# A change to a kernel

A Trainium2 kernel in Tile. Each change is traced through the code before it is run; then its result is given, and at the end why.

## The inputs

The reference program's inputs, by name, type and shape:

~~~text
x: float32 [16, 128, 128]
ctx_1024: float32 [16, 128, 128]
g_xattn: float32 [4]
g_ffn: float32 [4]
L0_xattn_W_proj: float32 [128, 128]
L0_xattn_b_proj: float32 [128]
L0_ffn_Wg: float32 [128, 8]
L0_ffn_W1: float32 [8, 128, 256]
L0_ffn_W2: float32 [8, 128, 256]
L0_ffn_W3: float32 [8, 256, 128]
L1_xattn_gamma_x: float32 [128]
L1_xattn_beta_x: float32 [128]
L1_xattn_gamma_l: float32 [128]
L1_xattn_beta_l: float32 [128]
L1_xattn_Wq: float32 [128, 512]
L1_xattn_Wkv: float32 [128, 1024]
L1_xattn_Wo: float32 [512, 128]
L1_ffn_router_w: float32 [16, 128]
L1_ffn_router_bias: float32 [16]
L1_ffn_up_proj: float32 [16, 128, 64]
L1_ffn_gate_proj: float32 [16, 128, 64]
L1_ffn_down_proj: float32 [16, 64, 128]
L1_ffn_sh_gate: float32 [128, 128]
L1_ffn_sh_up: float32 [128, 128]
L1_ffn_sh_down: float32 [128, 128]
L2_xattn_W_q: float32 [128, 128]
L2_xattn_b_q: float32 [128]
L2_xattn_W_k: float32 [128, 128]
L2_xattn_b_k: float32 [128]
L2_xattn_W_v: float32 [128, 128]
L2_xattn_b_v: float32 [128]
L2_xattn_W_out: float32 [128, 128]
L2_xattn_b_out: float32 [128]
L2_ffn_W_r: float32 [128, 128]
L2_ffn_W_k: float32 [128, 128]
L2_ffn_W_v: float32 [128, 128]
L2_ffn_mu_r: float32 [128]
L2_ffn_mu_k: float32 [128]
L3_xattn_Wq: float32 [128, 128]
L3_xattn_bq: float32 [128]
L3_xattn_Wk: float32 [128, 128]
L3_xattn_bk: float32 [128]
L3_xattn_Wv: float32 [128, 128]
L3_xattn_bv: float32 [128]
L3_xattn_Wo: float32 [128, 128]
L3_xattn_bo: float32 [128]
L3_ffn_Wr: float32 [8, 128]
L3_ffn_W1: float32 [8, 512, 128]
L3_ffn_b1: float32 [8, 512]
L3_ffn_W2: float32 [8, 128, 512]
L3_ffn_b2: float32 [8, 128]
~~~

## The kernel

This version passes the check below. Parts that the changes do not touch are left out, as marked.

~~~python
from contextlib import ExitStack
from functools import partial
import numpy as np
import concourse.bass as bass
import concourse.tile as tile
from concourse import mybir
from concourse.masks import make_identity
from concourse._compat import with_exitstack
F32 = mybir.dt.float32
FR = mybir.dt.float32r
BF = mybir.dt.bfloat16
F16 = mybir.dt.float16
# ... lines 13 to 16 left out
DRAM = bass.MemoryType.DRAM
P = 128
B = 16
G = 4
NG = B // G
N = G * P
EPS = 1e-5
BIG = 1e30
# ... lines 25 to 46 left out
SPLIT = {
# ... lines 48 to 53 left out
def flamingo_kernel(ctx: ExitStack, tc: tile.TileContext, x_in, ctx_in, const, cols, rows, mats,
                    split2, split3, split4, ffn0, ffn3, fixed, out):
    nc = tc.nc
    keep = ctx.enter_context(tc.tile_pool(name="keep", bufs=1))
    small = ctx.enter_context(tc.tile_pool(name="small", bufs=3))
    grp = ctx.enter_context(tc.tile_pool(name="grp", bufs=2))
    psum = ctx.enter_context(tc.tile_pool(name="psum", bufs=6, space=PSUM))
    dram = ctx.enter_context(tc.tile_pool(name="dram", bufs=1, space=DRAM))
    def s_tile(name, dtype=F32):
        return psum.tile([P, N], dtype, tag="s", name=name)
    def y_tile(name):
        return psum.tile([P, N], F32, tag="y", name=name, bufs=1)
    def c_tile(name, dtype=F32):
        return psum.tile([P, N], dtype, tag="c", name=name, bufs=1)
    def flat(ap):
        return ap.rearrange("p a b -> p (a b)")
    def by(ap, n):
        return ap.rearrange("p (a b) -> p a b", a=n)
    def over(ap, axis, n):
        shape = list(ap.shape)
        shape.insert(axis, n)
        return ap.unsqueeze(axis).to_broadcast(shape)
    def mm3(dst, lhsT, rhs, start=True, stop=True):
        nc.tensor.matmul(dst, lhsT=lhsT[0], rhs=rhs[0], start=start, stop=False)
        nc.tensor.matmul(dst, lhsT=lhsT[1], rhs=rhs[0], start=False, stop=False)
        nc.tensor.matmul(dst, lhsT=lhsT[0], rhs=rhs[1], start=False, stop=stop)
    def part(pair, *at):
        return tuple(t[at] for t in pair)
    def cols_of(pair, at, n):
        return part(pair, slice(None), slice(at, at + n))
    def pair_of(pool, tag, name, shape=(P, N), bufs=None):
        return tuple(pool.tile(list(shape), FR, tag=f"{tag}{i}", name=f"{name}_{i}", bufs=bufs)
                     for i in "HL")
    def split_sb(pair, src, copy, rest):
        copy(pair[0], src)
        rest.tensor_sub(pair[1], src, pair[0].bitcast(F32))
        return pair
    def split_ps(pair, src):
        nc.scalar.copy(pair[0], src)
        nc.vector.tensor_sub(pair[1], src, pair[0].bitcast(F32))
        return pair
    x_t = []
    for g in range(NG):
        x_t.append(keep.tile([P, G, P], F32, tag=f"x{g}", name=f"x{g}"))
# ... lines 98 to 103 left out
    def context(g, name):
        c = grp.tile([P, G, P], F32, tag="c", name=f"c_{name}")
        nc.sync.dma_start(c, tokens_of(ctx_in, g))
        return c
# ... lines 108 to 110 left out
    def col(name, i=0):
        at = COLS[name][0] + i
        return cols_sb[:, at : at + 1]
    def row(name):
        at, n = ROWS[name]
        return rows_sb[:, at : at + n]
# ... lines 117 to 119 left out
    def loads(pool, src, n, name):
        pair = pair_of(pool, name, name, (P, n))
        def piece(at):
            w = min(n - at, N)
            raw = grp.tile([P, N], F32, tag="raw", name=f"raw_{name}_{at}")[:, :w]
            nc.sync.dma_start(raw, src[:, at : at + w])
            split_sb(cols_of(pair, at, w), raw, nc.scalar.copy, nc.gpsimd)
        return pair, [partial(piece, at) for at in range(0, n, N)]
    def loads_experts(pool, src, name):
        got = [loads(pool, src[e], src.shape[2], f"{name}{e}") for e in range(8)]
        return [p for p, _ in got], [x for _, work in got for x in work]
    def named(layer, pair):
        layout = SPLIT[layer][0]
        def get(name, at=0, n=None):
            first, full = layout[name]
            return cols_of(pair, first + at, full if n is None else n)
        return get
    def do(*works):
        order = []
        for k, work in enumerate(works):
            pieces, a, b = work if isinstance(work, tuple) else (work, 0, 1)
            order += [(a + (b - a) * (i + 0.5) / len(pieces), k, i, piece)
                      for i, piece in enumerate(pieces)]
        for *_, piece in sorted(order, key=lambda o: o[:3]):
            piece()
    def in_turn(pairs, lag):
        got, out = {}, []
# ... lines 147 to 159 left out
    first_context = context(0, "0_0")
# ... lines 161 to 187 left out
    for layer, name in ((0, "b_proj"), (4, "b_out2"), (6, "b_o3")):
        gated[layer] = keep.tile([P, P], F32, tag=f"gb{layer}", name=f"gb{layer}")
# ... lines 190 to 198 left out
    def halves(ap):
        return ap.rearrange("p (h r d) -> p r d h", h=8, r=2)
    def layernorm(src, name, by_half=False):
# ... lines 202 to 208 left out
        nc.vector.tensor_scalar(rstd, mv[:, :, 1], EPS, None, ALU.add)
        nc.gpsimd.tensor_tensor(rstd, rstd, power, ALU.pow)
        z = grp.tile([P, G, P], F32, tag="z", name=f"z_{name}")
        for b in range(G):
            dst, at = z[:, b, :], src[:, b, :]
            if by_half:
                dst, at = dst.rearrange("p (r d h) -> p r d h", h=8, r=2), halves(at)
            nc.vector.tensor_scalar(
                dst, at, mv[:, b, 0:1], rstd[:, b : b + 1], ALU.subtract, ALU.mult)
        return z
    def transposed(src, name, tile_of=c_tile):
        pt = tile_of(f"pt_{name}")
        for b in range(G):
            nc.tensor.transpose(pt[:, b * P : b * P + P], src[:, b, :], ident)
        return pt
    def normed_T(g, name, by_half=False):
        return transposed(layernorm(x_t[g], name, by_half), name)
    def normed_parts(pool, g, name, keep_full, bufs=None):
        pt = normed_T(g, name)
        full = None
        if keep_full:
            full = pool.tile([P, N], F32, tag="zT", name=f"zT_{name}", bufs=1)
            nc.scalar.copy(full, pt)
        return split_ps(pair_of(pool, "z", f"z_{name}", bufs=bufs), pt), full
    def add_bias(layer, g):
        nc.gpsimd.tensor_add(x_t[g], x_t[g], over(gated[layer], 1, G))
    def residual(layer, dst, src):
        nc.vector.scalar_tensor_tensor(dst, src, gate(layer), dst, ALU.mult, ALU.add)
    Q_PARTS = ((0, 3, 0, 1), (3, 2, 0, 1), (5, 1, 0, 1))
    K_PARTS = ((0, 3, 0, 0), (3, 2, 1, 0), (5, 1, 2, 0))
    def three_parts(rest, src, dst, sub):
        nc.scalar.copy(dst(0), src)
# ... lines 241 to 252 stand in the diff
                    tensor=store.tensor,
                    offset=store.offset + first * P * N + half * 64 * N,
                    ap=[[step * P * N, n], [8 * N, 8], [1, 8 * N]])
                at = 64 * half + 8 * i
# ... lines 257 to 262 stand in the diff
            self.strips, self.v, self.mx, self.y, self.po = [], {}, {}, {}, {}
            for i in range(2):
                qs = pool.tile([P, 8, N], BF, tag=f"qs{i}", name=f"qs{layer}_{i}", bufs=1)
                ks = pool.tile([P, 8, N], BF, tag=f"ks{i}", name=f"ks{layer}_{i}", bufs=1)
                for r in range(2):
# ... lines 268 to 280 stand in the diff
            if windowed:
                nc.tensor.matmul(by(s, 4), lhsT=ident_b, rhs=over(window, 1, 4),
                                 start=True, stop=False)
            at = slice(64 * r, 64 * r + rows)
            a, c = self.strips[g % 2] if queries_first else self.strips[g % 2][::-1]
# ... lines 286 to 290 left out
        def maxima(self, g):
            name = f"{self.layer}_{g}"
            def one(b, i, r):
                if (b, i, r) == (0, 0, 0):
                    self.mx[g] = self.pool.tile([P, 2, 8, G], F32, tag="mx", name=f"mx_{name}")
                s = self.products(g, b, i, r, 48, True, "s")
                nc.vector.tensor_reduce(
                    self.mx[g][:, r, 4 * i : 4 * i + 4, b], by(s, 4), AX.X, ALU.max)
            def store():
                mx = self.mx.pop(g).rearrange("p r h b -> p r (h b)")
                m3 = self.pool.tile([P, 2, 3, 8 * G], BF, tag="m3", name=f"m3_{name}")
                rest = self.pool.tile([P, 2, 8 * G], F32, tag="m_rest", name=f"mr_{name}")
                nc.vector.tensor_scalar(m3[:, :, 0, :], mx, -1.0, None, ALU.mult)
                nc.vector.scalar_tensor_tensor(
                    rest, mx, -1.0, m3[:, :, 0, :], ALU.mult, ALU.subtract)
                nc.vector.tensor_copy(m3[:, :, 1, :], rest)
                nc.vector.tensor_sub(m3[:, :, 2, :], rest, m3[:, :, 1, :])
                pt = c_tile(f"ptm_{name}", BF)
                for r in range(2):
                    nc.tensor.transpose(
                        pt[:96, r * P : r * P + P], m3[:, r].rearrange("p a h -> p (a h)"), ident_b)
                mT = self.pool.tile([96, 2, P], BF, tag="mT", name=f"mT_{name}", bufs=1)
                nc.vector.tensor_copy(mT, by(pt[:96, : 2 * P], 2))
                kept = dram.tile([2, 96, P], BF, tag=f"m_{name}", name=f"md_{name}")
# ... lines 315 to 321 left out
        def attend(self, g, pool_share=1):
# ... lines 323 to 332 left out
            def second(b, i, r, parts):
                name = f"{self.layer}_{g}_{b}"
                if (i, r) == (0, 0):
                    self.po[g, b] = s_tile(f"po_{name}")
# ... lines 337 to 350 left out
                nc.vector.tensor_reduce(
                    y3, po[:, :, 0:24].rearrange("p h (a d) -> p h d a", a=3), AX.X, ALU.add)
                nc.vector.tensor_mul(
                    self.y[g][:, b, :].rearrange("p (h d) -> p h d", d=8), y3, over(rec, 2, 8))
            return in_turn([(partial(first, b, i, r), partial(second, b, i, r))
                            for b in range(G) for i in range(2) for r in range(2)], 2)
        def finish(self, g):
# ... lines 358 to 364 stand in the diff
                    at = slice(b * P, b * P + P)
                    nc.tensor.matmul(po[:, at], lhsT=yT[:, at], rhs=self.w_out,
                                     start=True, stop=True)
                residual(self.layer, x_t[g], by(po, G))
            return [one]
    def top2(l, n_experts, given_probs, rev, name):
        shape = [P, G, n_experts]
        w = small.tile([P, 16, G], F32, tag="w", name=f"w_{name}")
        picked, best = [], []
        for i in range(2):
            m = small.tile([P, G], F32, tag=f"m{i}", name=f"m_{name}_{i}")
            nc.vector.tensor_reduce(m, l, AX.X, ALU.max)
            eq = small.tile(shape, F32, tag=f"eq{i}", name=f"eq_{name}_{i}")
            nc.vector.tensor_tensor(eq, l, over(m, 2, n_experts), ALU.is_ge)
            nc.vector.tensor_mul(eq, eq, over(rev, 1, G))
            rm = small.tile([P, G], F32, tag="rm", name=f"rm_{name}_{i}")
            nc.vector.tensor_reduce(rm, eq, AX.X, ALU.max)
            one = small.tile(shape, F32, tag=f"one{i}", name=f"one_{name}_{i}")
            nc.vector.tensor_tensor(one, eq, over(rm, 2, n_experts), ALU.is_equal)
            picked.append(one)
            best.append(m)
            if i == 0:
                rest = small.tile(shape, F32, tag="rest", name=f"rest_{name}")
                nc.vector.scalar_tensor_tensor(rest, one, -BIG, l, ALU.mult, ALU.add)
                l = rest
# ... lines 390 to 408 left out
    def router(zT, weights, n_experts, name):
        po = by(c_tile(f"lg_{name}")[:, : G * n_experts], G)
# ... lines 411 to 414 left out
    def stored_weights(pool, w, n_experts, name):
        n = n_experts * G
        pt = c_tile(f"ptw_{name}")[:n, :P]
        nc.tensor.transpose(pt, flat(w)[:, :n], ident)
        wT = pool.tile([n, P], F32, tag="wT", name=f"wT_{name}")
        nc.vector.tensor_copy(wT, pt)
        store = dram.tile([n_experts, G, P], F32, tag=f"w_{name}", name=f"wd_{name}")
        nc.sync.dma_start(store.rearrange("e b t -> (e b) t"), wT)
        return store.rearrange("e b t -> e (b t)")
    def from_channels(pool, layer, g, py):
        yT = pool.tile([P, G, P], F32, tag="yT", name=f"yT_{layer}_{g}", bufs=1)
        nc.scalar.copy(flat(yT), py)
        residual(layer, x_t[g], by(transposed(yT, f"y_{layer}_{g}"), G))
    def glu(pool, z, w_silu, w_lin, pw, name):
        u = s_tile(f"u_{name}")
        mm3(u, w_silu, z)
        v = s_tile(f"v_{name}")
        mm3(v, w_lin, z)
        a = pool.tile([P, N], F32, tag="silu", name=f"silu_{name}", bufs=2)
        nc.scalar.activation(a, u, AF.Tanh, scale=0.5)
        nc.vector.scalar_tensor_tensor(a, a, 1.0, u, ALU.add, ALU.mult)
        h = pool.tile([P, N], F32, tag="h", name=f"h_{name}", bufs=2)
        if pw is None:
            nc.vector.scalar_tensor_tensor(h, a, 0.5, v, ALU.mult, ALU.mult)
# ... lines 439 to 463 stand in the diff
        def begin(self, g):
            def normed():
                self.got[g] = normed_parts(self.pool, g, f"1_{g}", True)
            def routed():
                z, zT = self.got[g]
                l = small.tile([P, G, 8], F32, tag="l", name=f"l1_{g}")
                nc.vector.tensor_copy(l, router(zT, mat("wg"), 8, f"1_{g}"))
                w = top2(l, 8, False, const_of("rev8"), f"1_{g}")
                self.got[g] = z, stored_weights(self.pool, w, 8, f"1_{g}")
            return [normed, routed]
        def experts(self, g):
            z_pw = [None, None, None]
            def up(e, c):
                if (e, c) == (0, 0):
                    z_pw[:] = *self.got.pop(g), None
# ... lines 479 to 485 stand in the diff
            def down(e, c, h):
                mm3(self.got[g], cols_of(self.w[e], 512 + c * P, P), h,
                    start=(e == 0 and c == 0), stop=(e == 7 and c == 1))
            return in_turn([(partial(up, e, c), partial(down, e, c))
                            for e in range(8) for c in range(2)], 2)
        def finish(self, g):
            return [lambda: from_channels(self.pool, 1, g, self.got.pop(g))]
    class Layer2:
        def __init__(self, pool, w):
            self.pool, self.w, self.got = pool, w, {}
            self.pool2 = None
        def begin(self, g):
            def normed(kind):
                if kind == "x":
                    z = layernorm(context(g, f"2_{g}"), f"2c_{g}")
                else:
                    z = layernorm(layernorm(x_t[g], f"2_{g}"), f"2l_{g}")
                pt = transposed(z, f"2{kind}_{g}")
                n = self.pool.tile([P, N], F32, tag="kf", name=f"n{kind}_{g}", bufs=1)
                nc.vector.tensor_scalar(
                    n, pt, col(f"gamma_{kind}"), col(f"beta_{kind}"), ALU.mult, ALU.add)
                self.got[g, kind] = split_sb(
                    pair_of(self.pool, f"n{kind}", f"n{kind}s_{g}", bufs=2 if kind == "x" else 1),
                    n, nc.scalar.copy, nc.gpsimd)
            return [partial(normed, "x"), partial(normed, "l")]
        def values(self, g, c):
            def one(b):
                if b == 0:
                    self.got[g, c // 2, "v"] = self.pool.tile(
                        [P, G, 2, 4, 65], F32, tag="v", name=f"v2_{g}_{c}", bufs=2)
                    nc.gpsimd.memset(self.got[g, c // 2, "v"][:, :, :, :, 64:65], 1.0)
                s = s_tile(f"v_{g}_{c}_{b}")
                for i, kind in enumerate("xl"):
                    mm3(s[:, i * 256 : i * 256 + 256],
                        cols_of(self.got[g, kind], b * P, P), self.w("wv1", c * P, 256))
                nc.scalar.copy(self.got[g, c // 2, "v"][:, b, :, :, 0:64],
                               s.rearrange("p (i h d) -> p i h d", i=2, d=64))
            return [partial(one, b) for b in range(G)]
        def project(self, g, c):
            pool, name = self.pool, f"{g}_{c}"
            def queries():
                s = s_tile(f"q2_{name}")
                mm3(s, self.w("wq1", c * P, P), self.got[g, "l"])
                self.got[g, c, "q"] = split_ps(pair_of(pool, "q", f"q2s_{name}"), s)
# ... lines 530 to 547 left out
        def attend(self, g, c):
# ... lines 549 to 603 left out
        def out(self, g, half):
            def one(b2):
                y = self.got[g, half, "y"]
                name = f"{g}_{half}_{b2}"
                pt = s_tile(f"pty2_{name}")
# ... lines 609 to 613 left out
                yT = self.pool.tile([P, N], F32, tag="k_rot", name=f"yT2_{name}", bufs=1)
# ... lines 615 to 623 left out
    class Layer3:
        def __init__(self, pool, w):
            self.pool, self.w, self.got = pool, w, {}
        def begin(self, g):
            def normed():
                self.got[g] = normed_parts(self.pool, g, f"3_{g}", True)
            def routed():
                z, zT = self.got[g]
                l = small.tile([P, G, 16], F32, tag="l16", name=f"l3_{g}")
                nc.vector.tensor_add(
                    l, router(zT, mat("router"), 16, f"3_{g}"), over(row("router_bias"), 1, G))
                w = top2(l, 16, False, const_of("rev16"), f"3_{g}")
                self.got[g] = z, stored_weights(self.pool, w, 16, f"3_{g}")
            return [normed, routed]
        def experts(self, g):
            pool, w = self.pool, self.w
            got = []
            def up(e):
                if e < 0:
                    got[:] = self.got.pop(g)
# ... lines 644 to 646 left out
                pw = pool.tile([P, N], F32, tag="pw", name=f"pw3_{g}_{e}", bufs=3)
                for i in range(2):
                    nc.sync.dma_start(
                        pw[64 * i : 64 * i + 64],
                        stored[2 * e + i : 2 * e + i + 1].to_broadcast([64, N]))
                return glu(pool, z, w("gate", e * P, P), w("up", e * P, P), pw, f"3_{g}_{e}")
            def down(e, h):
                mm3(self.got[g], w("sh_down") if e < 0 else w("down", e * P, P), h,
                    start=(e < 0), stop=(e == 7))
            return in_turn([(partial(up, e), partial(down, e)) for e in range(-1, 8)], 2)
        def finish(self, g):
            return [lambda: from_channels(self.pool, 3, g, self.got.pop(g))]
    class Layer4(Attend16):
# ... lines 660 to 691 stand in the diff
        def begin(self, g):
            def one():
                zT = self.got[g] = self.pool.tile([P, N], F32, tag="zT", name=f"zT5_{g}")
                nc.scalar.copy(zT, normed_T(g, f"5_{g}"))
            return [one]
        def mix(self, g):
            def one():
                pool, zT = self.pool, by(self.got.pop(g), G)
                mixed = []
                for i, name in enumerate(("mu_r", "mu_k")):
                    m = pool.tile([P, G, P], F32, tag=f"mix{i}", name=f"mix_{g}_{i}")
                    nc.gpsimd.memset(m[:, :, 0:1], 0.0)
                    nc.vector.tensor_scalar(
                        m[:, :, 1:P], zT[:, :, 0 : P - 1], one_mu[:, i : i + 1], None, ALU.mult)
                    nc.vector.scalar_tensor_tensor(m, zT, col(name), m, ALU.mult, ALU.add)
                    mixed.append(m)
                pr = s_tile(f"r5_{g}")
# ... lines 709 to 713 left out
                pk = s_tile(f"k5_{g}")
# ... lines 715 to 718 left out
                pv = s_tile(f"v5_{g}")
                for b in range(G):
                    at = slice(b * P, b * P + P)
                    nc.tensor.matmul(pv[:, at], lhsT=k[:, at], rhs=mat("w_v"), start=True, stop=True)
                nc.vector.scalar_tensor_tensor(r, r, 1.0, by(pv, G), ALU.add, ALU.mult)
                nc.vector.scalar_tensor_tensor(x_t[g], r, half_gate5, x_t[g], ALU.mult, ALU.add)
# ... lines 725 to 731 stand in the diff
            self.shut = pool.tile([P, P], F32, tag="shut", name="shut")
        @staticmethod
# ... lines 734 to 754 stand in the diff
                z, _ = normed_parts(pool2, g, f"6_{g}", False)
                add_bias(6, g)
                s = c_tile(f"q6_{g}")
# ... lines 758 to 775 stand in the diff
                nc.scalar.mul(flat(self.mean[:, g * G : (g + 1) * G, :]), pm, 1.0 / P)
            return [one]
        def choose(self):
# ... lines 779 to 786 stand in the diff
                eq = pool.tile([P, P], F32, tag="teq", name=f"teq_{i}")
                nc.vector.scalar_tensor_tensor(
                    eq, left, m, const_of("revlag"), ALU.is_ge, ALU.mult)
                rm = small.tile([P, 1], F32, tag="trm", name=f"trm_{i}")
# ... lines 791 to 803 stand in the diff
                nc.vector.tensor_reduce(m, a, AX.X, ALU.max)
                nc.vector.tensor_sub(a, a, over(m, 2, P))
                nc.scalar.activation(a, a, AF.Exp)
                den = small.tile([P, G], F32, tag="ad", name=f"ad_{g}")
                nc.vector.tensor_reduce(den, a, AX.X, ALU.add)
                nc.vector.reciprocal(den, den)
# ... lines 810 to 825 stand in the diff
                    at = slice(b * P, b * P + P)
                    nc.tensor.matmul(po[:, at], lhsT=aT[:, at], rhs=mat("wo3"),
                                     start=True, stop=True)
                residual(6, x_t[g], by(po, G))
            return [one, two]
    class Layer7:
        def __init__(self, pool, w):
            self.pool, self.w, self.got, self.acc = pool, w, {}, {}
        def begin(self, g):
            def normed():
                self.got[g] = normed_parts(self.pool, g, f"7_{g}", True)
            def routed():
                z, zT = self.got[g]
                po = router(zT, mat("wr3"), 8, f"7_{g}")
                m = small.tile([P, G], F32, tag="m7", name=f"m7_{g}")
                nc.vector.tensor_reduce(m, po, AX.X, ALU.max)
                l = small.tile([P, G, 8], F32, tag="l", name=f"l7_{g}")
                nc.vector.tensor_sub(l, po, over(m, 2, 8))
                nc.scalar.activation(l, l, AF.Exp)
                den = small.tile([P, G], F32, tag="d7", name=f"d7_{g}")
                nc.vector.tensor_reduce(den, l, AX.X, ALU.add)
                nc.vector.reciprocal(den, den)
                nc.vector.tensor_mul(l, l, over(den, 2, 8))
                w = top2(l, 8, True, const_of("rev8"), f"7_{g}")
                self.got[g] = z, stored_weights(self.pool, w, 8, f"7_{g}")
            return [normed, routed]
        def experts(self, g):
            pool, got = self.pool, {}
            def up(e, c):
                if (e, c) == (0, 0):
                    got["z"], got["stored"] = self.got.pop(g)
# ... lines 857 to 859 left out
                mm3(s, cols_of(self.w[e], c * P, P), got["z"])
                h = pool.tile([P, N], F32, tag="h", name=f"h_{name}", bufs=4)
                nc.scalar.activation(h, s, AF.Gelu, bias=col("b1", 4 * e + c))
                return split_sb(
                    pair_of(pool, "h", f"hs_{name}", bufs=5), h,
                    nc.scalar.copy if c % 2 else nc.vector.tensor_copy,
                    nc.gpsimd if c % 2 else nc.vector)
            def down(e, c, h):
                if c == 0:
                    pw = got["pw"] = pool.tile([P, N], F32, tag="pw", name=f"pw7_{g}_{e}", bufs=2)
                    nc.sync.dma_start(pw, got["stored"][e : e + 1].to_broadcast([P, N]))
                    got["py"] = (s_tile if e % 2 else y_tile)(f"py7_{g}_{e}")
                mm3(got["py"], cols_of(self.w[e], 512 + c * P, P), h, start=(c == 0), stop=(c == 3))
# ... lines 873 to 876 left out
                nc.vector.scalar_tensor_tensor(
                    y, got["py"], col("b2", e), got["pw"], ALU.add, ALU.mult)
# ... lines 879 to 882 left out
        def finish(self, g):
            def one():
                residual(7, x_t[g], by(transposed(self.acc.pop(g), f"y7_{g}"), G))
                nc.sync.dma_start(tokens_of(out, g), x_t[g])
            return [one]
    def open_pool(name, bufs=2, side="left"):
        return tc.alloc_tile_pool(name=name, bufs=bufs, side=side, reuse_waits="tile")
    w4pool = open_pool("w4", 1)
# ... lines 891 to 910 stand in the diff
    a.release()
    w2pool = open_pool("w2", 1, side="right")
    a = open_pool("a2", side="right")
    w2, work2 = loads(w2pool, split2, SPLIT[2][1], "w2_")
    l2 = Layer2(a, named(2, w2))
    do(e[2][9:] + l1.finish(2) + e[3] + l1.finish(3), (work2, 0.1, 0.5), (l2.begin(0), 0.6, 0.7),
       (l2.values(0, 0) + l2.project(0, 0), 0.8, 1))
    f.release()
    w1pool.release()
    w3pool = open_pool("w3", 1)
    f = open_pool("f3")
    b2 = open_pool("b2", side="right")
    l2.pool2 = b2
    w3, work3 = loads(w3pool, split3, SPLIT[3][1], "w3_")
    l3 = Layer3(f, named(3, w3))
    e = [l3.experts(g) for g in range(NG)]
    for g in range(NG):
        more = g < NG - 1
        units = l2.attended(g)
        before = [] if g == 0 else e[g - 1] + l3.finish(g - 1)
        do((units, 0, 18),
           (l2.project(g, 1), 1, 3.5), (l2.values(g, 2), 5, 9), (l2.project(g, 2), 5, 7.5),
           (l2.project(g, 3), 9, 11.5), (l2.out(g, 0), 10.5, 12.5),
           (l2.begin(g + 1) if more else [], 12, 13),
           (l2.project(g + 1, 0) if more else [], 14.5, 17),
           (l2.values(g + 1, 0) if more else [], 14, 18),
           (l3.begin(g - 1) if g else [], 0, 1), (before, 3, 18),
           (work3 if g == 0 else [], 0, 18))
        do(l2.out(g, 1))
    b2.release()
    a.release()
# ... lines 942 to 980 stand in the diff
        if g < NG - 1:
# ... lines 982 to 988 stand in the diff
    half = 32
    inv = (1.0 / np.float32(10000.0) ** (np.arange(0, 64, 2, dtype=np.float32) / np.float32(64)))
    theta = np.arange(P, dtype=np.float32)[None, :] * inv.astype(np.float32)[:, None]
# ... lines 992 to 1001 left out
def _fixed():
    rows = np.ones((5, 8, N), np.float32)
    rows[0] = SHIFT
    return rows.astype(mybir.dt.np(BF))
def _packed(inputs):
    a = {k: np.asarray(v) for k, v in inputs.items()}
    cat = np.concatenate
    def by_rows(w):
        return w.reshape(-1, P, w.shape[1]).transpose(1, 0, 2).reshape(P, -1)
    def by_half(w):
        return w.reshape(8, 2, 8, -1).transpose(1, 2, 0, 3).reshape(P, -1)
    wk = a["L1_xattn_Wkv"][:, :512]
    rot = wk.reshape(P, 8, 2, 32)[:, :, ::-1].reshape(P, 512)
    cols = {
        "gamma_x": a["L1_xattn_gamma_x"], "beta_x": a["L1_xattn_beta_x"],
        "gamma_l": a["L1_xattn_gamma_l"], "beta_l": a["L1_xattn_beta_l"],
        "b_q2": by_half(a["L2_xattn_b_q"]), "b_k2": by_half(a["L2_xattn_b_k"]),
        "mu_r": a["L2_ffn_mu_r"], "mu_k": a["L2_ffn_mu_k"],
        "b_q3": a["L3_xattn_bq"], "b_k3": a["L3_xattn_bk"],
        "b1": a["L3_ffn_b1"].reshape(32, P).T, "b2": a["L3_ffn_b2"].T,
    }
    rows = {
        "g_xattn": a["g_xattn"], "g_ffn": a["g_ffn"], "b_proj": a["L0_xattn_b_proj"],
        "b_out2": a["L2_xattn_b_out"], "b_v2": a["L2_xattn_b_v"], "b_v3": a["L3_xattn_bv"],
        "b_o3": a["L3_xattn_bo"], "router_bias": a["L1_ffn_router_bias"],
    }
    mats = {
        "wproj": a["L0_xattn_W_proj"].T, "wg": a["L0_ffn_Wg"],
        "wq1": a["L1_xattn_Wq"], "wk1": wk, "wkrot1": rot, "wv1": a["L1_xattn_Wkv"][:, 512:],
        "wo1": by_rows(a["L1_xattn_Wo"]),
        "router": a["L1_ffn_router_w"].T,
        "up": a["L1_ffn_up_proj"].transpose(1, 0, 2).reshape(P, 1024),
        "gate": a["L1_ffn_gate_proj"].transpose(1, 0, 2).reshape(P, 1024),
# ... lines 1035 to 1045 stand in the diff
        a["L0_ffn_W1"], a["L0_ffn_W2"],
        a["L0_ffn_W3"].reshape(8, 2, P, P).transpose(0, 2, 1, 3).reshape(8, P, 256),
    ], axis=2)
# ... lines 1049 to 1059 left out
    for i, (layout, _) in SPLIT.items():
        out[f"split{i}"] = cat([mats[n] for n in layout], axis=1)
    return {**out, "ffn0": ffn0, "ffn3": ffn3, "fixed": _fixed()}
def kernel(**inputs):
# ... lines 1064 to 1067 left out
    for name, a in _packed(inputs).items():
        a = np.ascontiguousarray(a)
        arrays[f"in_{name}_dram"] = a
        args.append(nc.dram_tensor(
            f"in_{name}_dram", a.shape, mybir.dt.from_np(a.dtype), kind="ExternalInput").ap())
    args.append(nc.dram_tensor("out_0_dram", (B, P, P), F32, kind="ExternalOutput").ap())
# ... lines 1074 to 1077 left out
~~~

## The check

Each version is built for the chip and then run in the instruction-level simulator with its race detector on. The run must end, and the outputs must be finite and agree with the reference within bounds. A version can fail by a data race, a semaphore race, a deadlock, NaN or inf, wrong values, a read of memory that it has not written, or a refusal by the build. The simulator fills memory that was never written with NaN and refuses most reads of bytes that still belong to an earlier tile. Tile gives a tile its slot at its first write; tiles of one tag take their slots in the order in which the code first writes them, while other ready work may be reordered; a deadlock over slots is found when the kernel is built.

## Change 1, to the kernel above

~~~diff
--- before.py
+++ after.py
@@ -241,12 +241,14 @@
         sub(rest, src, dst(0))
         nc.vector.tensor_copy(dst(1), rest)
         nc.gpsimd.tensor_sub(dst(2), rest, dst(1))
-    def to_strips(pool, src, strips, products, name):
+    def to_parts(pool, src, name):
         parts = pool.tile([P, 3, N], BF, tag="parts", name=f"parts_{name}", bufs=1)
         rest = pool.tile([P, N], F32, tag="rest", name=f"rest_{name}", bufs=1)
         three_parts(rest, src, lambda i: parts[:, i, :], nc.vector.tensor_sub)
         store = dram.tile([3, P, N], BF, tag=f"parts_{name}", name=f"partsd_{name}")
         nc.sync.dma_start(store.rearrange("a p t -> p a t"), parts)
+        return store
+    def to_strips(store, strips, products):
         for half in range(2):
             for i, n, first, step in products:
                 src_ap = bass.AP(
@@ -257,6 +259,55 @@
                 nc.sync.dma_start(flat(strips[at : at + 8 * n]), src_ap)
     def heads(ap):
         return ap.rearrange("p b (h d) -> p b h d", d=8)
+    kept = {}
+    def store_values(pool, layer, g, src):
+        name = f"{layer}_{g}"
+        v = pool.tile([P, G, 16, 25], BF, tag="vp", name=f"vp{name}", bufs=1)
+        nc.gpsimd.memset(v[:, :, :, 24:25], 1.0)
+        rest = pool.tile([P, G, P], F32, tag="rest", name=f"rest_v{name}", bufs=1)
+        three_parts(heads(rest), heads(src), lambda i: v[:, :, :, 8 * i : 8 * i + 8],
+                    nc.gpsimd.tensor_sub)
+        store = kept["v", layer, g] = dram.tile(
+            [P, G, 16, 25], BF, tag=f"v_{name}", name=f"vd{name}")
+        nc.sync.dma_start(store, v)
+    def store_tile(pool, name, shape, src_of):
+        t = pool.tile(shape, F32, tag="out", name=f"out_{name}", bufs=1)
+        src_of(t)
+        store = dram.tile(shape, F32, tag=f"out_{name}", name=f"outd_{name}")
+        nc.sync.dma_start(store, t)
+        return store
+    def context_sides(pool, g):
+        got = {}
+        def layer0():
+            c = first_context if g == 0 else context(g, f"0_{g}")
+            cp = grp.tile([P, G, P], F32, tag="z", name=f"c0p_{g}")
+            for b in range(G):
+                nc.vector.tensor_copy(
+                    cp[:, b, :].rearrange("p (r d h) -> p r d h", h=8, r=2), halves(c[:, b, :]))
+            pt = transposed(cp, f"c0_{g}")
+            kept["k", 0, g] = to_parts(pool, pt, f"k0_{g}")
+            got["c"] = split_ps(pair_of(pool, "cT", f"cT_{g}", bufs=1), pt)
+            store_values(pool, 0, g, c)
+        def keys(name, to, bias):
+            s = s_tile(f"{to}_{g}")
+            mm3(s, w4(name), got["c"])
+            return lambda t: nc.scalar.activation(t, s, AF.Identity, bias=col(bias))
+        def values(name, to, bias):
+            s = s_tile(f"{to}_{g}")
+            for b in range(G):
+                mm3(s[:, b * P : b * P + P], cols_of(got["c"], b * P, P), w4(name))
+            return lambda t: nc.vector.tensor_add(t, by(s, G), over(row(bias), 1, G))
+        def layer4():
+            k = pool.tile([P, N], F32, tag="kq", name=f"k4s_{g}", bufs=1)
+            keys("wk2", "k4", "b_k2")(k)
+            kept["k", 4, g] = to_parts(pool, k, f"k4_{g}")
+            v = pool.tile([P, G, P], F32, tag="kq", name=f"v4s_{g}", bufs=1)
+            values("wv2", "v4", "b_v2")(v)
+            store_values(pool, 4, g, v)
+        def layer6():
+            kept["k", 6, g] = store_tile(pool, f"k6_{g}", [P, N], keys("wk3", "k6", "b_k3"))
+            kept["v", 6, g] = store_tile(pool, f"v6_{g}", [P, G, P], values("wv3", "v6", "b_v3"))
+        return [layer0, layer4, layer6]
     class Attend16:
         def __init__(self, pool, layer, w_out):
             self.pool, self.layer, self.w_out = pool, layer, w_out
@@ -268,13 +319,14 @@
                     nc.sync.dma_start(qs[64 * r + 51 : 64 * r + 52], fixed[0:1])
                     nc.sync.dma_start(ks[64 * r + 48 : 64 * r + 52], fixed[1:5])
                 self.strips.append((qs, ks))
-        def values(self, g, src):
-            v = self.pool.tile([P, G, 16, 25], BF, tag="v", name=f"v{self.layer}_{g}")
-            nc.gpsimd.memset(v[:, :, :, 24:25], 1.0)
-            rest = self.pool.tile([P, G, P], F32, tag="rest", name=f"rest_v{self.layer}_{g}", bufs=1)
-            three_parts(heads(rest), heads(src), lambda i: v[:, :, :, 8 * i : 8 * i + 8],
-                        nc.gpsimd.tensor_sub)
-            self.v[g] = v
+        def load(self, g):
+            def one():
+                qs, ks = self.strips[g % 2]
+                to_strips(kept.pop(("k", self.layer, g)), ks, K_PARTS)
+                to_strips(kept.pop(("q", self.layer, g)), qs, Q_PARTS)
+                self.v[g] = self.pool.tile([P, G, 16, 25], BF, tag="v", name=f"v{self.layer}_{g}")
+                nc.sync.dma_start(self.v[g], kept.pop(("v", self.layer, g)))
+            return [one]
         def products(self, g, b, i, r, rows, queries_first, name):
             s = s_tile(f"{name}_{self.layer}_{g}_{b}_{i}_{r}")
             windowed = self.layer == 0
@@ -358,7 +410,7 @@
             def one():
                 name = f"{self.layer}_{g}"
                 pt = transposed(self.y.pop(g), f"y_{name}")
-                yT = self.pool.tile([P, N], F32, tag="yT", name=f"yT_{name}", bufs=1)
+                yT = self.pool.tile([P, N], F32, tag="kq", name=f"yT_{name}", bufs=1)
                 nc.scalar.copy(yT, pt)
                 po = c_tile(f"po2_{name}")
                 for b in range(G):
@@ -439,25 +491,13 @@
         else:
             nc.vector.tensor_mul(h, v, pw)
             nc.vector.tensor_mul(h, h, a)
-        return split_sb(pair_of(pool, "h", f"hs_{name}", bufs=4), h, nc.scalar.copy, nc.gpsimd)
+        return split_sb(pair_of(pool, "h", f"hs_{name}", bufs=3), h, nc.scalar.copy, nc.gpsimd)
     class Layer0(Attend16):
-        def begin(self, g):
-            got = {}
-            def keys():
-                got["c"] = c = first_context if g == 0 else context(g, f"0_{g}")
-                cp = grp.tile([P, G, P], F32, tag="z", name=f"c0p_{g}")
-                for b in range(G):
-                    nc.vector.tensor_copy(
-                        cp[:, b, :].rearrange("p (r d h) -> p r d h", h=8, r=2), halves(c[:, b, :]))
-                to_strips(self.pool, transposed(cp, f"c0_{g}"), self.strips[g % 2][1], K_PARTS,
-                          f"k0_{g}")
-            def queries():
-                to_strips(self.pool, normed_T(g, f"0_{g}", True), self.strips[g % 2][0], Q_PARTS,
-                          f"q0_{g}")
-            def values():
-                self.values(g, got["c"])
+        def queries(self, g):
+            def one():
+                kept["q", 0, g] = to_parts(self.pool, normed_T(g, f"0_{g}", True), f"q0_{g}")
                 add_bias(0, g)
-            return [keys, queries, values]
+            return [one]
     class Layer1:
         def __init__(self, pool, w):
             self.pool, self.w, self.got = pool, w, {}
@@ -479,7 +519,7 @@
                     self.got[g] = y_tile(f"py1_{g}")
                 z, stored, _ = z_pw
                 if c == 0:
-                    z_pw[2] = self.pool.tile([P, N], F32, tag="pw", name=f"pw1_{g}_{e}", bufs=2)
+                    z_pw[2] = self.pool.tile([P, N], F32, tag="pw", name=f"pw1_{g}_{e}", bufs=3)
                     nc.sync.dma_start(z_pw[2], stored[e : e + 1].to_broadcast([P, N]))
                 return glu(self.pool, z, cols_of(self.w[e], c * P, P),
                            cols_of(self.w[e], 256 + c * P, P), z_pw[2], f"1_{g}_{e}_{c}")
@@ -660,32 +700,17 @@
         def __init__(self, pool, w, w_out):
             super().__init__(pool, 4, w_out)
             self.w = w
-        def begin(self, g):
-            pool, w, got = self.pool, self.w, {}
-            def keys():
-                c = got["c"] = split_ps(pair_of(pool, "z", f"cT4_{g}", bufs=1),
-                                        transposed(context(g, f"4_{g}"), f"c4_{g}"))
-                s = c_tile(f"k4_{g}")
-                mm3(s, w("wk2"), c)
-                k = pool.tile([P, N], F32, tag="kq", name=f"k4s_{g}", bufs=1)
-                nc.scalar.activation(k, s, AF.Identity, bias=col("b_k2"))
-                to_strips(pool, k, self.strips[g % 2][1], K_PARTS, f"k4_{g}")
-            def values():
-                s = c_tile(f"v4_{g}")
-                for b in range(G):
-                    mm3(s[:, b * P : b * P + P], cols_of(got["c"], b * P, P), w("wv2"))
-                vf = pool.tile([P, G, P], F32, tag="yT", name=f"vf4_{g}", bufs=1)
-                nc.vector.tensor_add(vf, by(s, G), over(row("b_v2"), 1, G))
-                self.values(g, vf)
-            def queries():
+        def queries(self, g):
+            pool = self.pool
+            def one():
                 z, _ = normed_parts(pool, g, f"4_{g}", False, 1)
                 add_bias(4, g)
                 s = c_tile(f"q4_{g}")
-                mm3(s, w("wq2"), z)
+                mm3(s, self.w("wq2"), z)
                 q = pool.tile([P, N], F32, tag="kq", name=f"q4s_{g}", bufs=1)
                 nc.scalar.activation(q, s, AF.Identity, bias=col("b_q2"))
-                to_strips(pool, q, self.strips[g % 2][0], Q_PARTS, f"q4_{g}")
-            return [keys, values, queries]
+                kept["q", 4, g] = to_parts(pool, q, f"q4_{g}")
+            return [one]
     class Layer5:
         def __init__(self, pool):
             self.pool, self.got = pool, {}
@@ -725,7 +750,7 @@
             return [one]
     class Layer6:
         def __init__(self, pool, pool2, w):
-            self.pool, self.pool2, self.w, self.v, self.got = pool, pool2, w, [], {}
+            self.pool, self.pool2, self.w, self.got = pool, pool2, w, {}
             self.scores = dram.tile([B, P, 2 * P], F32, tag="scores", name="scores")
             self.lags = dram.tile([B, P, P], F32, tag="lags", name="lags")
             self.mean = pool.tile([P, B, P], F32, tag="mean", name="mean")
@@ -734,21 +759,6 @@
         def skewed(t, g, pitch, per_batch):
             return bass.AP(tensor=t.tensor, offset=t.offset + g * G * per_batch,
                            ap=[[pitch, P], [per_batch, G], [1, P]])
-        def begin(self, g):
-            pool, pool2, w = self.pool, self.pool2, self.w
-            def context_side():
-                c = split_ps(pair_of(pool2, "z", f"cT6_{g}"),
-                             transposed(context(g, f"6_{g}"), f"c6_{g}"))
-                s = c_tile(f"v6_{g}")
-                for b in range(G):
-                    mm3(s[:, b * P : b * P + P], cols_of(c, b * P, P), w("wv3"))
-                self.v.append(pool.tile([P, G, P], F32, tag=f"v{g}", name=f"v6s_{g}"))
-                nc.vector.tensor_add(self.v[g], by(s, G), over(row("b_v3"), 1, G))
-                s = c_tile(f"k6_{g}")
-                mm3(s, w("wk3"), c)
-                kT = self.got[g] = pool2.tile([P, N], F32, tag="kT", name=f"kT6_{g}")
-                nc.scalar.activation(kT, s, AF.Identity, bias=col("b_k3"))
-            return [context_side]
         def score(self, g):
             pool2 = self.pool2
             def one():
@@ -758,18 +768,19 @@
                 mm3(s, self.w("wq3"), z)
                 qT = pool2.tile([P, N], F32, tag="qT", name=f"qT6_{g}")
                 nc.scalar.activation(qT, s, AF.Identity, bias=col("b_q3"))
-                kT = self.got.pop(g)
+                kT = pool2.tile([P, N], F32, tag="kT", name=f"kT6_{g}")
+                nc.sync.dma_start(kT, kept.pop(("k", 6, g)))
                 ps = c_tile(f"s6_{g}")
                 for b in range(G):
                     at = slice(b * P, b * P + P)
                     nc.tensor.matmul(ps[:, at], lhsT=qT[:, at], rhs=kT[:, at], start=True, stop=True)
-                s = pool2.tile([P, G, P], F32, tag="s", name=f"s6s_{g}")
+                s = pool2.tile([P, G, P], F32, tag="mix0", name=f"s6s_{g}")
                 nc.vector.tensor_copy(s, by(ps, G))
                 for r in range(2):
                     nc.sync.dma_start(
                         self.scores[g * G : (g + 1) * G, :, r * P : r * P + P].rearrange(
                             "b i t -> i b t"), s)
-                d = pool2.tile([P, G, P], F32, tag="d", name=f"d6_{g}")
+                d = pool2.tile([P, G, P], F32, tag="mix1", name=f"d6_{g}")
                 nc.sync.dma_start(d, self.skewed(self.scores, g, 2 * P + 1, 2 * P * P))
                 pm = c_tile(f"m6_{g}")
                 nc.tensor.matmul(pm, lhsT=ones, rhs=flat(d), start=True, stop=True)
@@ -779,8 +790,6 @@
             pool = self.pool
             left = pool.tile([P, P], F32, tag="left", name="left")
             nc.vector.tensor_reduce(left, self.mean.rearrange("p b u -> p u b"), AX.X, ALU.add)
-            chosen = pool.tile([P, P], F32, tag="chosen", name="chosen")
-            nc.vector.memset(chosen, 0.0)
             for i in range(5):
                 m = small.tile([P, 1], F32, tag="tm", name=f"tm_{i}")
                 nc.vector.tensor_reduce(m, left, AX.X, ALU.max)
@@ -791,13 +800,12 @@
                 nc.vector.tensor_reduce(rm, eq, AX.X, ALU.max)
                 one = pool.tile([P, P], F32, tag="tone", name=f"tone_{i}")
                 nc.vector.tensor_scalar(one, eq, rm, None, ALU.is_equal)
-                nc.vector.tensor_add(chosen, chosen, one)
                 nc.vector.scalar_tensor_tensor(left, one, -BIG, left, ALU.mult, ALU.add)
-            nc.vector.tensor_scalar(self.shut, chosen, -1.0, BIG, ALU.add, ALU.mult)
+            nc.vector.tensor_scalar(
+                self.shut, left, -BIG / 2, -BIG, ALU.is_ge, ALU.mult)
         def weigh(self, g):
-            pool2 = self.pool2
             def one():
-                a = pool2.tile([P, G, P], F32, tag="s", name=f"a6_{g}")
+                a = self.pool2.tile([P, G, P], F32, tag="s", name=f"a6_{g}")
                 nc.vector.tensor_add(
                     a, self.mean[:, g * G : (g + 1) * G, :], over(self.shut, 1, G))
                 m = small.tile([P, G], F32, tag="am", name=f"am_{g}")
@@ -810,16 +818,18 @@
                 nc.vector.tensor_mul(a, a, over(den, 2, P))
                 nc.sync.dma_start(
                     self.lags[g * G : (g + 1) * G].rearrange("b i t -> i b t"), a)
-                mix = pool2.tile([P, G, P], F32, tag="d", name=f"mix6_{g}")
+                mix = self.pool2.tile([P, G, P], F32, tag="d", name=f"mix6_{g}")
                 nc.sync.dma_start(mix, self.skewed(self.lags, g, P - 1, P * P))
-                self.got[g] = mix
+                v = self.pool2.tile([P, G, P], F32, tag="kT", name=f"v6_{g}")
+                nc.sync.dma_start(v, kept.pop(("v", 6, g)))
+                self.got[g] = mix, v
             def two():
-                mix = self.got.pop(g)
+                mix, v = self.got.pop(g)
                 pa = s_tile(f"pa6_{g}")
                 for b in range(G):
-                    nc.tensor.matmul(pa[:, b * P : b * P + P], lhsT=self.v[g][:, b, :],
+                    nc.tensor.matmul(pa[:, b * P : b * P + P], lhsT=v[:, b, :],
                                      rhs=mix[:, b, :], start=True, stop=True)
-                aT = pool2.tile([P, N], F32, tag="qT", name=f"aT6_{g}")
+                aT = self.pool2.tile([P, N], F32, tag="qT", name=f"aT6_{g}")
                 nc.scalar.copy(aT, pa)
                 po = s_tile(f"po6_{g}")
                 for b in range(G):
@@ -891,20 +901,24 @@
     w1pool = open_pool("w1", 1)
     f = open_pool("f1")
     a = open_pool("a0", side="right")
+    w4, work4 = loads(w4pool, split4, SPLIT[4][1], "w4_")
+    w4 = named(4, w4)
     l0 = Layer0(a, 0, mat("wproj"))
-    do(l0.begin(0))
+    c = [context_sides(a, g) for g in range(NG)]
+    do(c[0][:1] + l0.queries(0) + l0.load(0))
     other_loads()
     w1, work1 = loads_experts(w1pool, ffn0, "e1_")
-    w4, work4 = loads(w4pool, split4, SPLIT[4][1], "w4_")
-    w4 = named(4, w4)
     l1 = Layer1(f, w1)
-    do(l0.maxima(0), l0.begin(1), work1[:4])
-    do(l0.attend(0), (l0.maxima(1), 0, 0.7), work1[4:])
+    do(c[1][:1] + l0.queries(1) + l0.load(1))
+    do(l0.maxima(0), (work4, 0, 0.4), (c[0][1:], 0.5, 1))
+    do(l0.attend(0), (l0.maxima(1), 0, 0.6), work1,
+       c[1][1:] + c[2] + l0.queries(2))
+    do(l0.finish(0) + l0.load(2) + l1.begin(0))
     e = [l1.experts(g) for g in range(NG)]
-    do(l0.finish(0) + l1.begin(0) + l0.begin(2))
-    do((l0.attend(1), 0, 0.8), (l0.maxima(2), 0.4, 1), work4, (e[0][:9], 0.5, 1))
-    do(l0.finish(1) + l1.begin(1) + l0.begin(3))
-    do(l0.attend(2), (l0.maxima(3), 0.4, 1), (e[0][9:] + l1.finish(0) + e[1][:9], 0, 1))
+    do(l0.attend(1), (l0.maxima(2), 0.3, 0.8), (e[0][:9], 0.5, 1),
+       c[3] + l0.queries(3))
+    do(l0.finish(1) + l0.load(3) + l1.begin(1))
+    do(l0.attend(2), (l0.maxima(3), 0.3, 0.8), (e[0][9:] + l1.finish(0) + e[1][:9], 0, 1))
     do(l0.finish(2) + l1.begin(2))
     do(l0.attend(3), e[1][9:] + l1.finish(1) + e[2][:9])
     do(l0.finish(3) + l1.begin(3))
@@ -942,39 +956,28 @@
     w2pool.release()
     a = open_pool("a4", side="right")
     l4 = Layer4(a, w4, mat("wout2"))
-    do(l3.begin(3), l4.begin(0))
-    do(e[3] + l3.finish(3), l4.maxima(0), l4.begin(1))
+    do(l3.begin(3) + l4.queries(0) + l4.load(0) + l4.queries(1) + l4.load(1))
+    do(e[3] + l3.finish(3), l4.maxima(0) + l4.queries(2))
     f.release()
     w3pool.release()
     w7pool = open_pool("w7", 1)
-    f = open_pool("f5")
+    f = open_pool("f5", 1)
     l5 = Layer5(f)
+    l6 = Layer6(f, f, w4)
     w7, work7 = loads_experts(w7pool, ffn3, "e7_")
-    do(l4.attend(0), l4.maxima(1), work7[:8])
-    do(l4.finish(0))
-    do(l4.begin(2))
-    do(l4.attend(1), l4.maxima(2), work7[8:12])
-    do(l4.finish(1))
-    do(l4.begin(3))
-    do(l5.begin(0))
-    do(l4.attend(2), l4.maxima(3), work7[12:])
-    do(l4.finish(2))
-    do(l5.mix(0), l5.begin(1))
-    do(l4.attend(3), l5.mix(1), l5.begin(2))
-    do(l4.finish(3))
-    do(l5.mix(2), l5.begin(3))
-    do(l5.mix(3))
+    do(l4.attend(0), (l4.maxima(1), 0, 0.6), work7[:6], (l4.queries(3), 0.5, 1))
+    do(l4.finish(0) + l4.load(2) + l5.begin(0))
+    do(l4.attend(1), (l4.maxima(2), 0.3, 0.7), work7[6:12], l5.mix(0) + l6.score(0))
+    do(l4.finish(1) + l4.load(3) + l5.begin(1))
+    do(l4.attend(2), (l4.maxima(3), 0.3, 0.7), work7[12:], l5.mix(1) + l6.score(1))
+    do(l4.finish(2) + l5.begin(2))
+    do(l4.attend(3), l5.mix(2) + l6.score(2))
+    do(l4.finish(3) + l5.begin(3) + l5.mix(3) + l6.score(3))
     a.release()
-    f.release()
-    a = open_pool("a6", 1, side="right")
-    b6 = open_pool("b6", side="right")
-    l6 = Layer6(a, b6, w4)
-    for g in range(NG):
-        do(l6.begin(g))
-        do(l6.score(g))
     l6.choose()
-    f = open_pool("f7")
-    l7 = Layer7(f, w7)
+    l6.pool2 = b6 = open_pool("b6", side="right")
+    f7 = open_pool("f7", side="right")
+    l7 = Layer7(f7, w7)
     do(*(l6.weigh(g) for g in range(NG)))
     do(l7.begin(0))
     for g in range(NG):
@@ -982,7 +985,7 @@
             do(l7.begin(g + 1))
         do(l7.experts(g))
         do(l7.finish(g))
-    for pool in (b6, a, f, w7pool, w4pool):
+    for pool in (f7, b6, f, w7pool, w4pool):
         pool.release()
 def _constants():
     p = np.arange(P)
@@ -1035,11 +1038,11 @@
         "down": by_rows(a["L1_ffn_down_proj"].reshape(1024, P)),
         "sh_gate": a["L1_ffn_sh_gate"].T, "sh_up": a["L1_ffn_sh_up"].T,
         "sh_down": a["L1_ffn_sh_down"].T,
-        "wq2": by_half(a["L2_xattn_W_q"]).T, "wk2": by_half(a["L2_xattn_W_k"]).T,
-        "wv2": a["L2_xattn_W_v"].T,
+        "wq2": by_half(a["L2_xattn_W_q"]).T, "wk2": by_half(by_half(a["L2_xattn_W_k"]).T),
+        "wv2": by_half(a["L2_xattn_W_v"].T),
         "wout2": a["L2_xattn_W_out"].T,
         "w_r": a["L2_ffn_W_r"].T, "w_k": a["L2_ffn_W_k"].T, "w_v": a["L2_ffn_W_v"].T,
-        "wq3": a["L3_xattn_Wq"], "wk3": a["L3_xattn_Wk"], "wv3": a["L3_xattn_Wv"],
+        "wq3": a["L3_xattn_Wq"], "wk3": by_half(a["L3_xattn_Wk"]), "wv3": by_half(a["L3_xattn_Wv"]),
         "wo3": a["L3_xattn_Wo"], "wr3": a["L3_ffn_Wr"].T,
     }
     ffn0 = cat([
~~~

### Trace

1. Hunks in order.
- `to_strips` splits into `to_parts` (pool tags `parts`, `rest`, a DRAM store) and `to_strips` (store to strips).
- New `kept`, `store_values` (tag `vp`), `store_tile` (tag `out`), `context_sides` (tags `cTH`/`cTL` with bufs=1, `kq`, s tiles in PSUM).
- `Attend16.values` becomes `load`. `finish` uses tag `kq`.
- `glu` pair `h` goes from 4 to 3 slots, and Layer1 `pw` from 2 to 3.
- Layer0 and Layer4 keep only `queries`.
- Layer6 loses `begin`, takes K and V from DRAM, and renames tags to `mix0`/`mix1`. `choose` drops `chosen`.
- The schedule, pool order and `f5` with bufs 1 change. Four weights get `by_half` on their rows.

2. Channel order. `cp` holds `(r d h)` from `halves`, so `cT` has its channels permuted. `by_half` reshapes rows as 8,2,8 and transposes to (r, d, h), the same order. `wk2` is `by_half(by_half(W_k).T)`: outputs permuted to fit `b_k2`, then input rows permuted. `wv2`, `wk3` and `wv3` get input rows only, with natural outputs, which fits `b_v2`, `b_k3` and `b_v3`. Queries still use unpermuted inputs with `wq2`/`wq3`. `store_values(pool, 0, g, c)` takes natural `c`. The values are consistent.

3. `choose`. A picked lag has `left` near -1e30, so `is_ge -5e29` gives 0 and the product is -0. An unpicked lag gives 1 times -BIG = -1e30. The old form gave 0 and -1e30. Adding -0 to a score changes nothing, so this agrees.

4. Producers for every `kept` key.
- Layer 0: c[0][0], `queries(0)`, `load(0)` in turn; then the same for 1. c[2] and `queries(2)` come with `attend(0)`, `load(2)` after it. c[3] and `queries(3)` come with `attend(1)`, `load(3)` after it.
- Layers 4 and 6: c[0][1:] with `maxima(0)`, c[1][1:] and c[2] next, c[3] last, all long before `l4.load` and `l6.score`.
- Each key is popped once. `kept` inside `maxima.store` is a local of that function, so it does not disturb the outer dict.

5. Strip overwrites. `load(g)` writes `strips[g % 2]`. `load(2)` is traced after all of `attend(0)`, `load(3)` after `attend(1)`, in both layers. `maxima(2)` follows `load(2)`. Tag `v` has two slots, and v_2 reuses v_0 after `attend(0)`. No reader sees the wrong group.

6. Does `cT` with one slot close a cycle? c[0][0] writes cT_0; c[1][0] then writes cT_1; only afterwards do c[0][1] and c[0][2] read cT_0. So the writer of cT_1 must wait for readers that come later in the code. What does the block hold? The `c` tile `pt_c0_1` stays live, so `queries(1)`'s `pt`, then `parts_q0_1`, `load(1)` and the `ptm` of `maxima(0)` wait.

7. Are the cT_0 readers reachable meanwhile? They are the mm3 groups for k4, v4, k6 and v6. They need w4 (raw DMA, scalar copy, gpsimd sub; no `c` or `parts` tile in the printed lines) and s slots. The earlier s tiles are products of `maxima(0)` from `load(0)`, freed by `tensor_reduce` into mx_0.
- k4: its s tile is freed by the activation into `kq`; `to_parts(k4_0)` then waits behind `parts_q0_1`.
- v4: matmuls run; its s tile is held, because `kq` is busy. That is one of six slots.
- k6: activation goes into `out`, which is free. v6: its matmuls run in another s slot.
All reads of cT_0 are then done, cT_1 is written, and `pt_c0_1`, `parts_q0_1`, `k4_0` follow. No cycle exists if ready work passes blocked work, as the stated slot rule allows.

8. Is such overtaking already needed by the old code? `do(*(l6.weigh(g) ...))` sorts to one(0), one(1), one(2), one(3), two(0)...; `mix6_2` in tag `d` with two slots waits for two(0), later in code. That is the same pattern. The new `v` in tag `kT`, also two slots, adds the same wait: two(0) needs only mix6_0 and v6_0, both written. It ends without a cycle.

9. Later `cT` uses: c[1][1:] precedes c[2] in one list, and c[2] is finished before c[3]. Nothing crosses. `kq`: k is read by `to_parts` before v is written; `finish` and `queries` use it whole within one piece.

10. `h` with three slots. With lag 2, up(k), up(k+1), up(k+2) may precede down(k): three live pairs, exactly three slots. The body of `in_turn` is left out; the lag argument of 2 supports this count. Even a fourth pair written first would wait for down(k), which does not depend on it. The `h` F32 tile is consumed inside `up`.

11. x_t order. `l3.finish(0..2)` ran in the loop, so `l4.queries(0)`, `(1)` and `(2)` read finished layers. `l4.queries(3)` follows `l3.finish(3)`. `l5.begin(g)` follows `l4.finish(g)`, then `mix`, then `score` with `add_bias(6, g)`. Layer 3's `l4.maxima(0)` follows `load(0)`.

12. `f5` with bufs 1. `zT5_g` is popped in `mix(g)` before `begin(g+1)`. `mix0`/`mix1` are read by the r and k products before `s6s` and `d6` are written. qT and kT are used inside one piece. `mean`, `shut`, `left` live in `f`, released last. `self.pool2` is read at call time and so is `b6` in `weigh`.

13. Pool order. Left: w4, w7, f; right: a4 released, then b6, f7. The final release f7, b6, f, w7, w4 is last-in first-out on each side.

14. Operands. `store_values` uses gpsimd only on SBUF `c` or `v`; `to_parts` of PSUM `pt` uses vector for the subtraction and scalar for the copy. `vp` columns 0 to 23 come from three_parts and 24 from memset, so the DMA reads only written bytes. The DRAM readers in `to_strips` go through `store.tensor`, the other loads from `kept` take the DRAM tile itself; a DMA that reads what another wrote needs that one's completion semaphore (the Trainium skill's DMA page), and Tile tracks the tensor and places the wait.

15. Space. Stage `a0` gains vp 3200 + out 2048 + cT 4096 bytes, and the f1 side loses 4096 for `h` and gains 2048 for `pw`: about 7 KiB net. The total cannot be formed, since several tile lines are left out. The last stage drops `a6` and keeps `f`, also moderate.

16. Weighing. No wrong value, missing producer or race was found. The riskiest new access is the write of cT_1 ahead of the readers of cT_0; it closes on the s-tile matmuls of `keys` and `values`, which need nothing held by the block. The leftovers are a build refusal over space and a slot deadlock through unprinted lines. The forecast is a pass.

Verdict before the run: it passes the check (chance of passing: 75 in 100).

### Result

The version passed the check.

## Why change 1 passed

A near version read memory that it had not written, or went out of bounds:

~~~text
RuntimeError: Attempt to read data for sbuf tensor w4__H_127 (id: 27) accessed memory that's uninitialized
~~~

From that version to this one:

~~~diff
--- before.py
+++ after.py
@@ -911,5 +911,5 @@
     l1 = Layer1(f, w1)
     do(c[1][:1] + l0.queries(1) + l0.load(1))
-    do(l0.maxima(0), work4, c[0][1:])
+    do(l0.maxima(0), (work4, 0, 0.4), (c[0][1:], 0.5, 1))
     do(l0.attend(0), (l0.maxima(1), 0, 0.6), work1,
        c[1][1:] + c[2] + l0.queries(2))
~~~

The easiest place to break is the read of `w4` by the new `layer4` and `layer6` pieces. `keys` and `values` call `w4("wk2")`, `w4("wv2")`, `w4("wk3")` and `w4("wv3")`, while `work4` holds the pieces that fill that pair.

`do` only sorts pieces by `a + (b - a) * (i + 0.5) / len(pieces)`, and ties go to the earlier list. Tile orders a read after writes already issued; a read issued before its write finds nothing to wait for. That rule comes from the code and the message.

In the passing version `(work4, 0, 0.4)` puts every piece of `work4` below 0.4, for any piece count. `(c[0][1:], 0.5, 1)` puts its two pieces at 0.625 and 0.875. All of `w4` is written first.

In the near version both lists span 0 to 1. The two readers sit at 0.25 and 0.75. The last `work4` piece comes after the first reader for any piece count, and after the second too if there are three pieces or more; with two pieces it ties at 0.75 and goes first. The message names `w4__H`, the first half of that pair, as read uninitialized. The piece count and the column order of `SPLIT[4]` are not printed, so the exact matrix is not known; likely it is one read by `layer4` at 0.25.

The old code issued all of `work4` before `Layer4` read it.

On a chip. No chip run of this version is shown, and a pass in the simulator leaves that open.

The trace in hindsight. The forecast was right, but no step closed the riskiest read. Step 7 says the readers "need w4 (raw DMA, scalar copy, gpsimd sub...)" as a resource for the slot question and never computes the 0.4 against 0.625. Step 16 names cT_1 as the riskiest access instead.

Step 11 is false in "Layer 3's `l4.maxima(0)`": it belongs to Layer 4. Step 12 is false in saying that `f` is released last: the final loop releases `w7pool` and `w4pool` after it, as step 13 lists. What matters is that `f` outlives the uses of `mean`, `shut` and `left`, and it does.

Recounted and right: 3200 + 2048 + 4096 - 4096 + 2048 = 7296 bytes, and three live pairs with lag 2.

Step 10 rested on the left-out body of `in_turn`, step 15 on left-out tiles. The pass settles the slot cycle of steps 6 to 8 and the space doubt for this build.

To carry over. When a change moves reads of a loaded weight pair into the same interleaved `do` call as its load pieces, compute each piece's sort position and check that the last load piece comes before the first reader.
